# Reworking the Vector-engine minimum scan over the FFN product that feeds the last activation quantiser

A Trainium2 kernel in raw Bass, reviewed for correctness before it was run.

## The reference

~~~python
import numpy as np
import jax
import jax.numpy as jnp
def _softmax(x, axis=-1):
    return jax.nn.softmax(x, axis=axis)
def _gelu(x):
    return jax.nn.gelu(x, approximate=True)
def _silu(x):
    return jax.nn.silu(x)
def _sigmoid(x):
    return jax.nn.sigmoid(x)
def _layernorm(x, axis=-1, eps=1e-05):
    m = jnp.mean(x, axis=axis, keepdims=True)
    v = jnp.var(x, axis=axis, keepdims=True)
    return (x - m) / jnp.sqrt(v + eps)
def _scatter_add(tgt, idx, src, axis=0):
    return tgt.at[idx].add(src)
def _segment_sum(src, seg, n):
    return jax.ops.segment_sum(src, seg, n)
kernel_name = 'mk_xattn_ffn_d1_seqx_r8_068f8f'
def setup_inputs(seed: int=0):
    np.random.seed(seed)
    _w = jnp.asarray
    def _rec_inputs():
        import jax
        import jax.numpy as jnp
        _rk = jax.random.key(seed)
        x = -0.0005207 + 1.001 * jax.random.normal(jax.random.fold_in(_rk, 1), (8, 128, 512), jnp.float32)
        _lenS = 128 - jax.random.randint(jax.random.fold_in(_rk, 7), (8,), 0, max(1, 128 // 4) + 1, jnp.int32)
        _lenS2 = 128 - jax.random.randint(jax.random.fold_in(_rk, 8), (8,), 0, max(1, 128 // 4) + 1, jnp.int32)
        _ctx_4096P = jax.random.normal(jax.random.fold_in(_rk, 11), (8, 16, 512), jnp.float32)
        _ctx_4096c = jax.random.dirichlet(jax.random.fold_in(_rk, 511), 0.3 * jnp.ones((16,), jnp.float32), (8, 128))
        _ctx_4096t = jnp.einsum('bsk,bkd->bsd', _ctx_4096c, _ctx_4096P)
        _ctx_4096t = _ctx_4096t * jax.lax.rsqrt(jnp.mean(jnp.square(_ctx_4096t)) + 1e-12) * 0.953939
        ctx_4096 = -0.00010331 + 0.999899 * (_ctx_4096t + 0.3 * jax.random.normal(jax.random.fold_in(_rk, 611), (8, 128, 512), jnp.float32))
        return (x, ctx_4096)
    x, ctx_4096 = _rec_inputs()
    def _L0_xattn_setup():
        import jax, jax.numpy as jnp
        import numpy as np
        import math
        HIDDEN = 512
        N_HEADS = 32
        HEAD_DIM = 128
        N_KV_HEADS = 4
        N_GROUPS = N_HEADS // N_KV_HEADS
        key = jax.random.key(seed)
        ks = jax.random.split(key, 6)
        B, NL, S = (8, 64, 512)
        latents = jax.random.normal(ks[0], (B, NL, HIDDEN), dtype=jnp.float32)
        context = jax.random.normal(ks[1], (B, S, HIDDEN), dtype=jnp.float32)
        scale = 1.0 / math.sqrt(HIDDEN)
        Wq = jax.random.normal(ks[2], (HIDDEN, N_HEADS * HEAD_DIM), dtype=jnp.float32) * scale
        Wk = jax.random.normal(ks[3], (HIDDEN, N_KV_HEADS * HEAD_DIM), dtype=jnp.float32) * scale
        Wv = jax.random.normal(ks[4], (HIDDEN, N_KV_HEADS * HEAD_DIM), dtype=jnp.float32) * scale
        Wo = jax.random.normal(ks[5], (N_HEADS * HEAD_DIM, HIDDEN), dtype=jnp.float32) * scale
        return {'latents': latents, 'context': context, 'Wq': Wq, 'Wk': Wk, 'Wv': Wv, 'Wo': Wo}
    _L0_xattn_all = _L0_xattn_setup()
    _L0_xattn_in = {k: v for k, v in _L0_xattn_all.items() if k in ('Wq', 'Wk', 'Wv', 'Wo')}
    del _L0_xattn_all
    def _L0_ffn_setup():
        import jax, jax.numpy as jnp
        import numpy as np
        BLOCK = 32
        WBITS = 4
        ABITS = 16
        def _ste(x, dq):
            return x + jax.lax.stop_gradient(dq - x)
        def block_qdq_weight(w, block=BLOCK, bits=WBITS):
            out_f, in_f = w.shape
            wb = w.reshape(out_f, in_f // block, block)
            qmax = 2 ** (bits - 1) - 1
            scale = jnp.maximum(jnp.max(jnp.abs(wb), axis=-1, keepdims=True) / qmax, 1e-12)
            wq = jnp.clip(jnp.round(wb / scale), -qmax - 1, qmax) * scale
            return _ste(w, wq.reshape(out_f, in_f))
        def act_qdq(x, bits=ABITS):
            qmax = 2 ** bits - 1
            mn = jnp.minimum(jnp.min(x), 0.0)
            mx = jnp.maximum(jnp.max(x), 0.0)
            scale = jnp.maximum((mx - mn) / qmax, 1e-12)
            zp = jnp.clip(jnp.round(-mn / scale), 0, qmax)
            q = jnp.clip(jnp.round(x / scale) + zp, 0, qmax)
            return _ste(x, (q - zp) * scale)
        def fixed_qdq(x, scale, zp=0.0, bits=ABITS):
            qmax = 2 ** bits - 1
            q = jnp.clip(jnp.round(x / scale) + zp, 0, qmax)
            return _ste(x, (q - zp) * scale)
        key = jax.random.key(seed)
        k1, k2, k3, k4 = jax.random.split(key, 4)
        H, I = (512, 1376)
        x = jax.random.normal(k1, (2, 256, H), dtype=jnp.float32)
        w_gate = jax.random.normal(k2, (I, H), dtype=jnp.float32) * H ** (-0.5)
        w_up = jax.random.normal(k3, (I, H), dtype=jnp.float32) * H ** (-0.5)
        w_down = jax.random.normal(k4, (H, I), dtype=jnp.float32) * I ** (-0.5)
        return {'x': x, 'w_gate': w_gate, 'w_up': w_up, 'w_down': w_down}
    _L0_ffn_all = _L0_ffn_setup()
    _L0_ffn_in = {k: v for k, v in _L0_ffn_all.items() if k in ('w_gate', 'w_up', 'w_down')}
    del _L0_ffn_all
    return {'x': x, 'ctx_4096': ctx_4096, 'L0_xattn_Wq': _L0_xattn_in['Wq'], 'L0_xattn_Wk': _L0_xattn_in['Wk'], 'L0_xattn_Wv': _L0_xattn_in['Wv'], 'L0_xattn_Wo': _L0_xattn_in['Wo'], 'L0_ffn_w_gate': _L0_ffn_in['w_gate'], 'L0_ffn_w_up': _L0_ffn_in['w_up'], 'L0_ffn_w_down': _L0_ffn_in['w_down']}
def reference(x, ctx_4096, L0_xattn_Wq, L0_xattn_Wk, L0_xattn_Wv, L0_xattn_Wo, L0_ffn_w_gate, L0_ffn_w_up, L0_ffn_w_down):
    import jax
    import jax.numpy as jnp
    def _L0_xattn_ref(latents, context, Wq, Wk, Wv, Wo):
        import jax, jax.numpy as jnp
        import numpy as np
        import math
        HIDDEN = 512
        N_HEADS = 32
        HEAD_DIM = 128
        N_KV_HEADS = 4
        N_GROUPS = N_HEADS // N_KV_HEADS
        b, q_len, _ = latents.shape
        kv_len = q_len + context.shape[1]
        hidden_states = jnp.concatenate([context, latents], axis=1)
        q = (latents @ Wq).reshape(b, q_len, N_KV_HEADS, N_GROUPS, HEAD_DIM)
        k = (hidden_states @ Wk).reshape(b, kv_len, N_KV_HEADS, HEAD_DIM)
        v = (hidden_states @ Wv).reshape(b, kv_len, N_KV_HEADS, HEAD_DIM)
        scale = 1.0 / math.sqrt(HEAD_DIM)
        scores = jnp.einsum('bqhgd,bkhd->bhgqk', q, k) * scale
        attn = jax.nn.softmax(scores.astype(jnp.float32), axis=-1).astype(q.dtype)
        out = jnp.einsum('bhgqk,bkhd->bqhgd', attn, v)
        out = out.reshape(b, q_len, N_HEADS * HEAD_DIM)
        return out @ Wo
    def _L0_ffn_ref(x, w_gate, w_up, w_down):
        import jax, jax.numpy as jnp
        import numpy as np
        BLOCK = 32
        WBITS = 4
        ABITS = 16
        def _ste(x, dq):
            return x + jax.lax.stop_gradient(dq - x)
        def block_qdq_weight(w, block=BLOCK, bits=WBITS):
            out_f, in_f = w.shape
            wb = w.reshape(out_f, in_f // block, block)
            qmax = 2 ** (bits - 1) - 1
            scale = jnp.maximum(jnp.max(jnp.abs(wb), axis=-1, keepdims=True) / qmax, 1e-12)
            wq = jnp.clip(jnp.round(wb / scale), -qmax - 1, qmax) * scale
            return _ste(w, wq.reshape(out_f, in_f))
        def act_qdq(x, bits=ABITS):
            qmax = 2 ** bits - 1
            mn = jnp.minimum(jnp.min(x), 0.0)
            mx = jnp.maximum(jnp.max(x), 0.0)
            scale = jnp.maximum((mx - mn) / qmax, 1e-12)
            zp = jnp.clip(jnp.round(-mn / scale), 0, qmax)
            q = jnp.clip(jnp.round(x / scale) + zp, 0, qmax)
            return _ste(x, (q - zp) * scale)
        def fixed_qdq(x, scale, zp=0.0, bits=ABITS):
            qmax = 2 ** bits - 1
            q = jnp.clip(jnp.round(x / scale) + zp, 0, qmax)
            return _ste(x, (q - zp) * scale)
        sigmoid_scale = 1.0 / 65536.0
        wg = block_qdq_weight(w_gate)
        wu = block_qdq_weight(w_up)
        wd = block_qdq_weight(w_down)
        xq = act_qdq(x)
        up = act_qdq(jnp.einsum('bsh,ih->bsi', xq, wu))
        gate = act_qdq(jnp.einsum('bsh,ih->bsi', xq, wg))
        sig = fixed_qdq(jax.nn.sigmoid(gate), sigmoid_scale)
        gate = act_qdq(gate * sig)
        o = act_qdq(gate * up)
        return jnp.einsum('bsi,hi->bsh', o, wd)
    x = x + _L0_xattn_ref(_layernorm(x, axis=-1), ctx_4096, L0_xattn_Wq, L0_xattn_Wk, L0_xattn_Wv, L0_xattn_Wo)
    x = x + _L0_ffn_ref(_layernorm(x, axis=-1), L0_ffn_w_gate, L0_ffn_w_up, L0_ffn_w_down)
    return x
_drawn_inputs = setup_inputs
def setup_inputs(seed=0):
    import zlib
    import numpy as np
    out = dict(_drawn_inputs(seed))
    spreads = {}
    factors = {}
    for name, (base, spread) in spreads.items():
        noise = np.random.default_rng([zlib.crc32(name.encode()), seed]).standard_normal(out[name].shape)
        drawn = base * np.exp(spread * noise) if base else spread * noise
        out[name] = jnp.asarray(drawn.astype(out[name].dtype))
    for name, factor in factors.items():
        out[name] = (out[name] * factor).astype(out[name].dtype)
    return out
~~~

## The kernel before

This version passed the check below.

Parts that the change does not touch are left out, as marked.

~~~python
from contextlib import ExitStack
import concourse.bass as bass
from concourse import mybir
F32 = mybir.dt.float32
F16 = mybir.dt.float16
I32 = mybir.dt.int32
ALU = mybir.AluOpType
ACT = mybir.ActivationFunctionType
AX = mybir.AxisListType
P = 128
B, T, H = 8, 128, 512
TOK = B * T
HC = H // P
NG, GH, D = 4, 8, 128
FF = 1376
FT = -(-FF // P)
BLK = 32
QUADS = 16
UNITS = 3 * FT
X_SCALE = 2.0 ** 6
W_SCALE = 2.0 ** 10
QKV_SCALE = 2.0 ** 6
P_SCALE = 2.0 ** 12
PROJ_OUT = QKV_SCALE / (X_SCALE * W_SCALE)
HEAD_OUT = QKV_SCALE / (P_SCALE * QKV_SCALE)
WO_OUT = 1.0 / (QKV_SCALE * W_SCALE)
SCORE = float(D) ** -0.5 / QKV_SCALE ** 2
QMAX = 65535.0
ROUND1 = 1.5 * 2.0 ** 23
SIG_STEPS = 65536.0
WMAX = 7.0
KB = 256
AHEAD = 2
Q_AHEAD = 6
STEPS = NG * QUADS
LATE = STEPS - Q_AHEAD
CAP = QMAX + 0.5 - 2.0 ** -6
SIG_TOP = 11.090339630053647
LOWEST = ((0, 4), (4, 8), (8, FT))
XQ_PIECES = [(0, 0, 256), (0, 256, 512)] + [(c, 0, 512) for c in range(1, HC)] + [(c, 512, 1024) for c in range(HC)]
OQ_PIECES = [(0, 0, 2), (0, 2, 5), (0, 5, FT)] + [(b, *span) for b in range(1, B) for span in ((0, 5), (5, FT))]
X2_AT = {60: (0, 1), 61: (2, 3), 62: (4, 5), 63: (6,)}
EXT_AT = {51: 0, 53: 1, 55: 2, 57: 3, 61: 4, 62: 5, 63: 6}
EARLY = 4
SLOT_OF = (5, 9, 13, 25)
WO_AT = (1, 2, 3, 4, 5, 6, 13, 14)
WQ_AT = (7, 8, 8, 9, 10, 10, 11, 11)
# ... lines 48 to 58 left out
def build(nc, x, ctx_t, wq, wk, wv, wo, w_units, w_ready, out):
    stack = ExitStack()
    with stack:
        arena = stack.enter_context(nc.sbuf_tensor("arena", [P, 204 * KB], F32))
# ... lines 63 to 66 left out
        def small(name, shape, dt=F32):
            return stack.enter_context(nc.sbuf_tensor(name, shape, dt))
        def sem(name):
            return stack.enter_context(nc.semaphore(name))
        src_t = f16(0, 6 * 8192).rearrange("p (s r c t) -> p s r c t", s=6, r=2, c=HC)
        kv = f16(0, 5 * 8192).rearrange("p (s r t) -> p s r t", s=5, r=4)
        kv5 = f16(0, 5 * 8192).rearrange("p (s r u t) -> p s r u t", s=5, r=4, u=2)
        wq_s = f16(96, 8192).rearrange("p (r c n) -> p r c n", r=2, c=HC)
        wo_s = f16(112, 16384).rearrange("p (b r h n) -> p b r h n", b=2, r=2, h=GH)
        q_s = f16(144, 8192).rearrange("p (b r h t) -> p b r h t", b=2, r=2, h=GH)
        p_s = f32(160, 2048).rearrange("p (b c h t) -> p b c h t", b=2, c=2, h=4)
        p_16 = f16(0, 4096).rearrange("p (b r n) -> p b r n", b=2, r=2)
        pt_s = f16(8, 4096).rearrange("p (b r c t) -> p b r c t", b=2, r=2, c=2)
        o_s = f16(168, 1024).rearrange("p (r t) -> p r t", r=2)
        wq_raw = f32(170, 1024).rearrange("p (s c n) -> p s c n", s=2, c=HC)
        wo_raw = f32(174, 1024).rearrange("p (s n) -> p s n", s=2)
        f_raw = f32(178, 512)
        f_w = f32(180, 1024).rearrange("p (s n) -> p s n", s=2)
        f_out = f16(184, 2048).rearrange("p (s r n) -> p s r n", s=2, r=2)
        y = f32(188, 4096).rearrange("p (b h) -> p b h", b=B)
        ctx_raw = f32(144, 4096).rearrange("p (c t) -> p c t", c=HC)
        xln = f32(144, 4096).rearrange("p (b h) -> p b h", b=B)
        wkv_raw = f32(96, 4096).rearrange("p (m c n) -> p m c n", m=2, c=HC)
        wkv_s = f16(128, 8192).rearrange("p (m r c n) -> p m r c n", m=2, r=2, c=HC)
        wgu = f16(16, 2 * FT * 1024).rearrange("p (u r n) -> p u r n", u=2 * FT, r=2)
        xln2 = f32(112, 4096).rearrange("p (b h) -> p b h", b=B)
        x2t = f32(80, 4096).rearrange("p (c t) -> p c t", c=HC)
        xq = f16(0, 8192).rearrange("p (r c t) -> p r c t", r=2, c=HC)
        up = f32(60, FT * TOK).rearrange("p (t n) -> p t n", t=FT)
        gate = f32(104, FT * TOK).rearrange("p (t n) -> p t n", t=FT)
        oq = f16(104, 2 * FT * TOK).rearrange("p (r t n) -> p r t n", r=2, t=FT)
        wd_s = f16(148, FT * 1024).rearrange("p (u r n) -> p u r n", u=FT, r=2)
        ones = f32(178, P)
        sig = f32(170, 4096).rearrange("p (s n) -> p s n", s=4)
        x2t_i, up_i, gate_i, sig_i = (a.bitcast(I32) for a in (x2t, up, gate, sig))
        ident = small("ident", [P, P])
        warm = small("warm", [P, 512], F16)
        nraw = small("nraw", [P, 4])
        nmax = small("nmax", [P, 4])
        psums = small("psums", [P, 2, 4])
        rsum = small("rsum", [P, 2, 4])
        mhalf = small("mhalf", [P, B])
        bn = small("bn", [P, B, 6])
        mv = small("mv", [P, B, 2])
        veps = small("veps", [P, B])
        rstd = small("rstd", [P, B])
        amax = small("amax", [P, 2, 16])
        wscale = small("wscale", [P, 2, 16])
        winv = small("winv", [P, 2, 16])
        stats = small("stats", [P, 5, 2, 2 * FT + 1])
        x_worst = small("x_worst", [P, 4])
        top = small("top", [P, 4])
        spare = small("spare", [P, 1])
        top_i = top[:, :].bitcast(I32)
        y_ext = small("y_ext", [P, B, 2])
        worst = small("worst", [P, 2])
        worst_all = small("worst_all", [P, 2])
        qc = small("qc", [P, 5, 12])
        QX, QG, QU, QP, QO = range(5)
        psum = stack.enter_context(nc.psum_tensor("bank", [P, 8, 512], F32))
        banks = [psum[:, i, :] for i in range(8)]
        SC, OB, YB, QB, WB = 0, 4, 5, 6, 7
        def UP_BANK(n):
            return (4 + n) % 8
        ctx_loaded = [sem(f"ctx_loaded{c}") for c in range(HC + 1)]
        wk_loaded = [sem(f"wk_loaded{c}") for c in range(HC)]
        wv_loaded, x_loaded = sem("wv_loaded"), sem("x_loaded")
        wq_loaded = [sem("wq_loaded0"), sem("wq_loaded1")]
        wo_loaded = [sem("wo_loaded0"), sem("wo_loaded1")]
        f_loaded, w_stored = sem("f_loaded"), [sem("w_stored0"), sem("w_stored1")]
        wg_loaded, wu_loaded, wd_loaded = sem("wg_loaded"), sem("wu_loaded"), sem("wd_loaded")
        stored = sem("stored")
        ident_set, mhalf_set, stats_set, warm_set = sem("ident_set"), sem("mhalf_set"), sem("stats_set"), sem("warm_set")
        src_hi, src_lo = sem("src_hi"), sem("src_lo")
        wk_hi, wk_lo, wv_hi, wv_lo = sem("wk_hi"), sem("wk_lo"), sem("wv_hi"), sem("wv_lo")
        kv_mm, kv_hi, kv_free = sem("kv_mm"), sem("kv_hi"), sem("kv_free")
        xt_mm, xt_hi, xt_free = sem("xt_mm"), sem("xt_hi"), sem("xt_free")
        ln_stat, ln_mv = sem("ln_stat"), sem("ln_mv")
        ln_var, ln_rstd, ln_out = sem("ln_var"), sem("ln_rstd"), sem("ln_out")
        wq_hi, wq_lo, wo_hi, wo_lo = sem("wq_hi"), sem("wq_lo"), sem("wo_hi"), sem("wo_lo")
        nraw_out = sem("nraw_out")
        sc_mm, max_out, exp_out, rsum_out, norm_out = (sem(n) for n in ("sc_mm", "max_out", "exp_out", "rsum_out", "norm_out"))
        p_hi, p_lo, pt_loaded = sem("p_hi"), sem("p_lo"), [sem("pt_loaded0"), sem("pt_loaded1")]
        pv_mm, o_hi, o_lo = sem("pv_mm"), sem("o_hi"), sem("o_lo")
        wo_mm, y_add = sem("wo_mm"), sem("y_add")
        q_mm, q_hi, q_lo = sem("q_mm"), sem("q_hi"), sem("q_lo")
        amax_out, wscale_fl, wscale_out, w_norm, w_clip, w_round, w_dq, w_hi, w_lo = (
            sem(n) for n in ("amax_out", "wscale_fl", "wscale_out", "w_norm", "w_clip", "w_round", "w_dq", "w_hi", "w_lo"))
        ln2_stat, ln2_mv, ln2_var, ln2_rstd, ln2_out = (sem(n) for n in ("ln2_stat", "ln2_mv", "ln2_var", "ln2_rstd", "ln2_out"))
        x2_mm, x2_copied, y_ext_out, x2_stat = sem("x2_mm"), sem("x2_copied"), sem("y_ext_out"), sem("x2_stat")
        o_stat = sem("o_stat")
        ones_set = sem("ones_set")
        x_turned, x_top, x_spread = (sem(n) for n in ("x_turned", "x_top", "x_spread"))
        worst_out, worst_red, q_inv, dve_chain = (sem(n) for n in ("worst_out", "worst_red", "q_inv", "dve_chain"))
        xq_round, xq_hi, xq_lo = (sem(n) for n in ("xq_round", "xq_hi", "xq_lo"))
        g_mm, g_free, u_mm, u_free = sem("g_mm"), sem("g_free"), sem("u_mm"), sem("u_free")
        g_round, g_arg, sig_out, sig_round, gs_out = (sem(n) for n in ("g_round", "g_arg", "sig_out", "sig_round", "gs_out"))
        top_round, top_arg, top_step, top_out = (sem(n) for n in ("top_round", "top_arg", "top_step", "top_out"))
        p_round, u_round, o_prod = sem("p_round"), sem("u_round"), sem("o_prod")
        oq_round, oq_hi, oq_lo = sem("oq_round"), sem("oq_hi"), sem("oq_lo")
        d_mm, y_ready = sem("d_mm"), sem("y_ready")
        wq_d = wq.rearrange("(c p) n -> p c n", p=P)
        wk_d = wk.rearrange("(c p) n -> p c n", p=P)
        wv_d = wv.rearrange("(c p) n -> p c n", p=P)
# ... lines 171 to 177 left out
        def _(sp):
# ... lines 179 to 218 left out
            for t in range(STEPS):
                for v in units_at(t, 4):
                    store_unit(v)
                for n in wo_at(t - 1):
                    load_wo(n + 2) if (n + 2) % GH >= 2 else None
                for n in wq_at(t - 1):
                    load_wq(n + 2) if (n + 2) % GH >= 2 else None
                if t % QUADS == 5 and t < STEPS - QUADS:
                    load_wq((t // QUADS + 1) * GH)
# ... lines 228 to 249 left out
            for b in range(B - 1):
                sp.wait_ge(y_ready, b + 1)
                sp.dma_start(out_d[:, b, :], y[:, b, :]).then_inc(stored, 16)
            for half in range(2):
                sp.wait_ge(y_ready, B + half)
                sp.dma_start(out_d[:, B - 1, half * 256:half * 256 + 256],
                             y[:, B - 1, half * 256:half * 256 + 256]).then_inc(stored, 16)
            sp.wait_ge(stored, 16 * (B + 1))
        @block.tensor
        def _(pe):
            def three(bank, a, b, chunks, start=True, stop=True):
                last = None
                for c in range(chunks):
                    for n, (i, j) in enumerate(((0, 0), (0, 1), (1, 0))):
                        last = nc.tensor.matmul(bank, a(i, c), b(j, c), start=start and c == 0 and n == 0,
                                                stop=stop and c == chunks - 1 and n == 2)
                return last
            def k_tile(slot, n, half, g):
                pe.wait_ge(kv_free, n)
                three(banks[g][:, :], lambda r, c: wkv_s[:, 0, r, c, g * D:(g + 1) * D],
                      lambda r, c: src_t[:, slot, r, c, half * 512:(half + 1) * 512], HC).then_inc(kv_mm, 1)
            def v_tile(slot, n, tile, j):
                pe.wait_ge(kv_free, n)
# ... lines 273 to 280 left out
            def keep_warm(n):
                for _ in range(n):
                    nc.tensor.matmul(banks[OB][:, :], warm[:, 0:P], warm[:, :], start=True, stop=True)
            pe.wait_ge(warm_set, 1)
            keep_warm(10)
# ... lines 286 to 412 left out
            pe.wait_ge(x_top, 1)
            nc.tensor.matmul(banks[SC + 1][:, 0:2], ones[0:1, :], x_worst[0:1, 0:2], start=True, stop=True).then_inc(x_spread, 1)
            transpose_x2(B - 1)
            keep_warm(14)
            def ffn_part(m, th, t, c, bank):
# ... lines 418 to 421 left out
                return mm
            def gate_tiles(th, first):
                for t in range(first, FT):
                    pe.wait_ge(g_free, th * FT + t + 1)
                    for c in range(HC):
                        mm = ffn_part(0, th, t, c, t % 4)
                    mm.then_inc(g_mm, 1)
            pe.wait_ge(wg_loaded, 16 * FT)
            for half in range(2):
                pe.wait_ge(xq_lo, half + 1)
                for t in range(3):
                    for n, (i, j) in enumerate(((0, 0), (0, 1), (1, 0))):
                        nc.tensor.matmul(banks[t][:, half * 256:half * 256 + 256], wgu[:, t, i, 0:P],
                                         xq[:, j, 0, half * 256:half * 256 + 256], start=half == 0 and n == 0, stop=False)
            for c in range(1, HC):
                pe.wait_ge(xq_lo, c + 2)
# ... lines 438 to 452 left out
            for n in range(2 * FT):
# ... lines 454 to 457 left out
                if n < 2 * FT - 1:
                    for c in range(HC):
                        mm = ffn_part(1, n // FT, n % FT, c, UP_BANK(n))
                    mm.then_inc(u_mm, 1)
            for half in range(2):
                pe.wait_ge(u_free, 2 * FT + half - 8)
                for c in range(HC):
                    for n, (i, j) in enumerate(((0, 0), (0, 1), (1, 0))):
                        mm = nc.tensor.matmul(banks[UP_BANK(2 * FT - 1 + half)][:, 0:256],
                                              wgu[:, 2 * FT - 1, i, c * P:(c + 1) * P],
                                              xq[:, j, c, 512 + half * 256:768 + half * 256],
                                              start=c == 0 and n == 0, stop=c == HC - 1 and n == 2)
                mm.then_inc(u_mm, 1)
# ... lines 471 to 474 left out
            for b in range(B):
# ... lines 476 to 478 left out
                for k, (at, to) in enumerate(parts):
                    for t in range(FT):
                        for i, (batch, first, end) in enumerate(OQ_PIECES):
                            if batch == b and first == t:
                                pe.wait_ge(oq_lo, i + 1)
                        for m, (h, r) in enumerate(((0, 0), (0, 1), (1, 0))):
# ... lines 485 to 488 left out
        def _(act):
# ... lines 490 to 497 left out
            def unit_hi(v):
# ... lines 499 to 501 left out
                hi(f_out[:, v % 2, 0], f_w[:, v % 2], W_SCALE).then_inc(w_hi, 1)
            def k_hi(n, src, half, g, bank):
                act.wait_ge(kv_mm, n)
                at = half * 512 + src * TOK
                hi(kv[:, 1 + g, 0, at:at + 512], banks[bank][:, :], PROJ_OUT).then_inc(kv_hi, 1)
            def v_hi(n, col, bank):
# ... lines 508 to 518 left out
            def exps(t):
# ... lines 520 to 522 left out
                for hh in range(4):
                    bank = banks[SC + 2 * (t % 2) + hh // 2]
                    nc.scalar.activation(p_s[:, t % 2, :, hh, :],
                                         bank[:, (hh % 2) * 256:(hh % 2) * 256 + 256].rearrange("p (c t) -> p c t", c=2), ACT.Exp,
                                         bias=nmax[:, hh:hh + 1], scale=SCORE,
                                         accum_out=psums[:, t % 2, hh:hh + 1]).then_inc(exp_out, 1)
            def p_upper(t):
                act.wait_ge(norm_out, t + 1)
# ... lines 531 to 596 left out
            act.wait_ge(q_inv, 1)
            for c, first, end in XQ_PIECES:
                rounded(x2t_i[:, c, first:end], x2t[:, c, first:end], QX).then_inc(xq_round, 1)
            act.wait_ge(ident_set, 2)
            nc.scalar.activation(spare[:, :], ident[:, 0:1], ACT.Sigmoid)
# ... lines 602 to 607 left out
            for t in range(FT):
# ... lines 609 to 615 left out
                act.wait_ge(g_arg, t + 1)
                nc.scalar.activation(sig[:, t % 4, :], sig[:, t % 4, :], ACT.Sigmoid).then_inc(sig_out, 1)
                act.wait_ge(sig_out, t + 1)
                nc.scalar.activation(sig_i[:, t % 4, :], sig[:, t % 4, :], ACT.Copy, scale=SIG_STEPS).then_inc(sig_round, 1)
            def p_rounded(t):
                rounded(gate_i[:, t, :], gate[:, t, :], QP).then_inc(p_round, 1)
# ... lines 622 to 624 left out
            act.wait_ge(q_inv, 4)
            rounded(up_i[:, 0, 0:512], up[:, 0, 0:512], QU).then_inc(u_round, 1)
            rounded(up_i[:, 0, 512:TOK], up[:, 0, 512:TOK], QU).then_inc(u_round, 1)
            for t in range(1, FT):
                rounded(up_i[:, t, :], up[:, t, :], QU).then_inc(u_round, 1)
            def oq_half(i):
                b, first, end = OQ_PIECES[i]
                act.wait_ge(oq_round, i + 1)
                hi(oq[:, 0, first:end, b * P:(b + 1) * P], up_i[:, first:end, b * P:(b + 1) * P], 0.5).then_inc(oq_hi, 1)
            act.wait_ge(q_inv, 5)
            for i, (b, first, end) in enumerate(OQ_PIECES):
                rounded(up_i[:, first:end, b * P:(b + 1) * P], up[:, first:end, b * P:(b + 1) * P], QO).then_inc(oq_round, 1)
                if i < 3:
                    oq_half(i)
                elif i >= 4:
                    oq_half(i - 1)
            oq_half(len(OQ_PIECES) - 1)
        @block.vector
        def _(dve):
            def lo(dst, src, part, scale):
                return nc.vector.scalar_tensor_tensor(out=dst, in0=src, scalar=scale, in1=part, op0=ALU.mult, op1=ALU.subtract)
            chained = [0]
            def chain(instruction):
# ... lines 648 to 653 left out
            nc.vector.memset(mhalf[:, :], -0.5).then_inc(mhalf_set, 1)
            nc.vector.memset(stats[:, :, :, :], 0.0).then_inc(stats_set, 1)
            dve.wait_ge(stats_set, 1)
            def k_lo(n, src, half, g, bank):
                dve.wait_ge(kv_hi, n)
                at = half * 512 + src * TOK
                lo(kv[:, 1 + g, 1, at:at + 512], banks[bank][:, :], kv[:, 1 + g, 0, at:at + 512], PROJ_OUT).then_inc(kv_free, 1)
            def v_lo(n, col, bank):
# ... lines 662 to 682 left out
            def maxima(t):
                dve.wait_ge(sc_mm, t + 1)
                s = SC + 2 * (t % 2)
                nc.vector.tensor_reduce(nraw[:, :], psum[:, s:s + 2, :].rearrange("p b (h t) -> p (b h) t", h=2),
                                        AX.X, ALU.max, negate=True).then_inc(nraw_out, 1)
                dve.wait_ge(nraw_out, t + 1)
                nc.vector.tensor_scalar(nmax[:, :], nraw[:, :], SCORE, None, ALU.mult).then_inc(max_out, 1)
            def p_lower(t):
                dve.wait_ge(p_hi, t + 1)
# ... lines 692 to 695 left out
            def unit_scales(v):
                s = v % 2
                dve.wait_ge(f_loaded, (v + 1) * 16)
                if v >= 2:
                    dve.wait_ge(w_dq, v - 1)
                nc.vector.tensor_reduce(amax[:, s, :], f_raw.rearrange("p (n k) -> p n k", k=BLK), AX.X, ALU.max,
                                        apply_absolute_value=True).then_inc(amax_out, 1)
                dve.wait_ge(amax_out, v + 1)
                nc.vector.tensor_scalar(wscale[:, s, :], amax[:, s, :], 1.0 / WMAX, 1e-12, ALU.mult, ALU.max).then_inc(wscale_fl, 1)
                dve.wait_ge(wscale_fl, v + 1)
                nc.vector.reciprocal(winv[:, s, :], wscale[:, s, :]).then_inc(wscale_out, 1)
            def unit_round(v):
# ... lines 708 to 710 left out
                dve.wait_ge(w_clip, v + 1)
                nc.vector.tensor_scalar(w, w, ROUND1 + WMAX, ROUND1, ALU.min, ALU.subtract).then_inc(w_round, 1)
            def unit_lo(v):
                dve.wait_ge(w_hi, v + 1)
                lo(f_out[:, v % 2, 1], f_w[:, v % 2], f_out[:, v % 2, 0], W_SCALE).then_inc(w_lo, 1)
            def y_extremes(b):
                nc.vector.tensor_reduce(y_ext[:, b, 0:1], y[:, b, :], AX.X, ALU.max)
                nc.vector.tensor_reduce(y_ext[:, b, 1:2], y[:, b, :], AX.X, ALU.min).then_inc(y_ext_out, 1)
            def ln2_stats(b):
                dve.wait_ge(y_add, (NG - 1) * B + b + 1)
# ... lines 721 to 723 left out
                dve.wait_ge(ln2_mv, b + 1)
                nc.vector.tensor_scalar(veps[:, b:b + 1], mv[:, b, 1:2], 1e-5, None, ALU.add).then_inc(ln2_var, 1)
            def ln2_apply(b):
                dve.wait_ge(ln2_rstd, b + 1)
                nc.vector.tensor_scalar(xln2[:, b, :], y[:, b, :], mv[:, b, 0:1], rstd[:, b:b + 1], ALU.subtract, ALU.mult).then_inc(ln2_out, 1)
            def ln2_extremes(b):
                y_extremes(b)
                dve.wait_ge(ln2_rstd, b + 1)
                dve.wait_ge(y_ext_out, b + 1)
                nc.vector.tensor_scalar(stats[:, QX, :, b], y_ext[:, b, :], mv[:, b, 0:1], rstd[:, b:b + 1],
                                        ALU.subtract, ALU.mult).then_inc(x2_stat, 1)
            def add_y(t):
                b = t % QUADS // 2
                dve.wait_ge(wo_mm, t + 1)
                nc.vector.scalar_tensor_tensor(out=y[:, b, :], in0=banks[YB][:, :], scalar=WO_OUT, in1=y[:, b, :],
                                               op0=ALU.mult, op1=ALU.add).then_inc(y_add, 1)
            for c in range(HC):
                dve.wait_ge(wk_hi, c + 1)
# ... lines 742 to 748 left out
            for slot in range(32):
                if slot == 8:
# ... lines 751 to 753 left out
                    dve.wait_ge(ln_mv, B)
                    nc.vector.tensor_scalar(veps[:, :], mv[:, :, 1], 1e-5, None, ALU.add).then_inc(ln_var, 1)
                    dve.wait_ge(ln_rstd, 1)
                    for b in range(B):
                        nc.vector.tensor_scalar(xln[:, b, :], y[:, b, :], mv[:, b, 0:1], rstd[:, b:b + 1],
                                                ALU.subtract, ALU.mult).then_inc(ln_out, 1)
                if slot == 24:
                    q_lower(0)
# ... lines 762 to 831 left out
            def worst_of(q, n):
                if q == QX:
                    nc.vector.tensor_reduce(worst[:, 0:1], stats[:, q, 0, 0:n + 1], AX.X, ALU.max)
                    red = nc.vector.tensor_reduce(worst[:, 1:2], stats[:, q, 1, 0:n + 1], AX.X, ALU.min, negate=True)
                elif q == QP:
                    nc.vector.tensor_scalar(worst[:, 0:1], stats[:, q, 0, 0:1], 0.0, None, ALU.max)
                    red = nc.vector.tensor_reduce(worst[:, 1:2], stats[:, q, 1, 0:n + 1], AX.X, ALU.max)
                else:
                    red = nc.vector.tensor_reduce(worst[:, :], stats[:, q, :, 0:n + 1], AX.X, ALU.max)
                red.then_inc(worst_out, 1)
            def quantiser(q, floor, sign=1.0):
                c, above, below = qc[:, q, :], worst_all[:, 0:1], worst_all[:, 1:2]
                chain(nc.vector.tensor_scalar(c[:, 2:3], above, below, floor, ALU.add, ALU.max))
                chain(nc.vector.reciprocal(c[:, 4:5], c[:, 2:3]))
                nc.vector.tensor_scalar(c[:, 6:7], c[:, 4:5], sign * QMAX, None, ALU.mult)
                chain(nc.vector.tensor_scalar(c[:, 8:9], c[:, 4:5], -QMAX, None, ALU.mult))
                nc.vector.tensor_scalar(c[:, 11:12], above, c[:, 8:9], None, ALU.mult)
                chain(nc.vector.tensor_scalar(c[:, 5:6], below, c[:, 8:9], ROUND1, ALU.mult, ALU.subtract))
                chain(nc.vector.tensor_scalar(c[:, 0:1], c[:, 5:6], ROUND1, c[:, 11:12], ALU.add, ALU.add))
                nc.vector.tensor_scalar(c[:, 7:8], c[:, 0:1], -CAP, CAP, ALU.min, ALU.add).then_inc(q_inv, 1)
            def scale_of(q, worth):
                chain(nc.vector.tensor_scalar(qc[:, q, 3:4], qc[:, q, 2:3], worth, 1.0 / QMAX, ALU.mult, ALU.mult))
            def floor_of(q, worth):
                chain(nc.vector.reciprocal(qc[:, q, 0:1], worth))
                chain(nc.vector.tensor_scalar(qc[:, q, 1:2], qc[:, q, 0:1], QMAX * 1e-12, None, ALU.mult))
            dve.wait_ge(x2_stat, B)
            worst_of(QX, B)
            ln2_apply(B - 1)
            dve.wait_ge(x_turned, 1)
            nc.vector.tensor_reduce(x_worst[0:1, 0:2], banks[SC][0:1, 0:2 * P].rearrange("p (n k) -> p n k", n=2),
                                    AX.X, ALU.max).then_inc(x_top, 1)
            dve.wait_ge(x_spread, 1)
            chain(nc.vector.tensor_copy(worst_all[:, :], banks[SC + 1][:, 0:2]))
            quantiser(QX, QMAX * 1e-12)
            scale_of(QX, 1.0)
            chain(nc.vector.tensor_scalar(qc[:, QX, 9:10], qc[:, QX, 3:4], 2.0 / W_SCALE, None, ALU.mult))
            for i, (c, first, end) in enumerate(XQ_PIECES):
                dve.wait_ge(xq_round, i + 1)
                nc.vector.tensor_scalar(xq[:, 0, c, first:end], x2t_i[:, c, first:end], 0.5, None, ALU.mult).then_inc(xq_hi, 1)
                dve.wait_ge(xq_hi, i + 1)
                lo(xq[:, 1, c, first:end], x2t_i[:, c, first:end], xq[:, 0, c, first:end], 0.5).then_inc(xq_lo, 1)
            floor_of(QG, qc[:, QX, 9:10])
            def evacuate_half(half):
                n = 2 * FT - 1
                part = banks[UP_BANK(n + half)][:, 0:256]
                dve.wait_ge(u_mm, n + half + 1)
                nc.vector.tensor_scalar(up[:, FT - 1, 512 + half * 256:768 + half * 256], part, 1.0, None,
                                        ALU.mult, ALU.max, accum_out=stats[:, QU, 0, n + half:n + half + 1])
                nc.vector.tensor_reduce(stats[:, QU, 1, n + half:n + half + 1], part, AX.X, ALU.min, negate=True).then_inc(u_free, 1)
            def evacuate(dst, q, n, bank, mm_sem, free_sem):
                th, t = n // FT, n % FT
                dve.wait_ge(mm_sem, n + 1)
                nc.vector.tensor_scalar(dst[:, t, th * 512:(th + 1) * 512], banks[bank][:, :], 1.0, None,
                                        ALU.mult, ALU.max, accum_out=stats[:, q, 0, n:n + 1])
                nc.vector.tensor_reduce(stats[:, q, 1, n:n + 1], banks[bank][:, :], AX.X, ALU.min, negate=True).then_inc(free_sem, 1)
            for n in range(2 * FT):
                evacuate(gate, QG, n, n % FT % 4, g_mm, g_free)
# ... lines 889 to 893 left out
            dve.wait_ge(top_round, 1)
            nc.vector.tensor_scalar(top[:, 1:2], top_i[:, 0:1], qc[:, QG, 3:4], SIG_TOP, ALU.mult, ALU.min).then_inc(top_arg, 1)
            def sigmoid_input(t):
                dve.wait_ge(g_round, t + 1)
                if t >= 4:
                    dve.wait_ge(gs_out, t - 3)
                nc.vector.tensor_scalar(sig[:, t % 4, :], gate_i[:, t, :], qc[:, QG, 3:4], SIG_TOP, ALU.mult, ALU.min).then_inc(g_arg, 1)
            def gate_product(t):
                dve.wait_ge(sig_round, t + 1)
                nc.vector.tensor_tensor_reduce(gate[:, t, :], sig_i[:, t % 4, :], gate_i[:, t, :], -1.0, 0.0,
                                               ALU.mult, ALU.max, stats[:, QP, 1, t:t + 1]).then_inc(gs_out, 1)
            sigmoid_input(0)
            chain(nc.vector.tensor_scalar(qc[:, QG, 10:11], qc[:, QG, 3:4], 1.0 / SIG_STEPS, None, ALU.mult))
            floor_of(QP, qc[:, QG, 10:11])
            for t in range(FT):
                if t + 1 < FT:
                    sigmoid_input(t + 1)
                evacuate(up, QU, t, UP_BANK(t), u_mm, u_free)
                if t >= 1:
                    gate_product(t - 1)
                if t == 2:
                    dve.wait_ge(top_step, 2)
                    nc.vector.tensor_tensor(stats[:, QP, 0, 0:1], top_i[:, 3:4], top_i[:, 0:1], ALU.mult).then_inc(top_out, 1)
            gate_product(FT - 1)
            dve.wait_ge(top_out, 1)
            dve.wait_ge(gs_out, FT)
            worst_of(QP, FT)
            evacuate(up, QU, FT, UP_BANK(FT), u_mm, u_free)
            dve.wait_ge(worst_red, 2)
            quantiser(QP, qc[:, QP, 1:2], -1.0)
            scale_of(QP, qc[:, QG, 10:11])
            for n in range(FT + 1, 2 * FT - 1):
                evacuate(up, QU, n, UP_BANK(n), u_mm, u_free)
            evacuate_half(0)
            evacuate_half(1)
            dve.wait_ge(u_free, 2 * FT + 1)
            worst_of(QU, 2 * FT)
            dve.wait_ge(worst_red, 3)
            quantiser(QU, qc[:, QG, 1:2])
            scale_of(QU, qc[:, QX, 9:10])
            chain(nc.vector.tensor_tensor(qc[:, QU, 10:11], qc[:, QU, 3:4], qc[:, QP, 3:4], ALU.mult))
            floor_of(QO, qc[:, QU, 10:11])
            def product(t, first, end, col, rounds):
                dve.wait_ge(u_round, rounds)
                return nc.vector.tensor_tensor_reduce(up[:, t, first:end], up_i[:, t, first:end], gate_i[:, t, first:end], 1.0, 0.0,
                                                      ALU.mult, ALU.max, stats[:, QO, 0, col:col + 1])
            dve.wait_ge(p_round, FT)
            product(0, 0, 512, FT, 1)
            product(0, 512, TOK, 0, 2).then_inc(o_prod, 1)
            for t in range(1, FT):
                product(t, 0, TOK, t, t + 2).then_inc(o_prod, 1)
            for k, (first, end) in enumerate(LOWEST):
                dve.wait_ge(o_prod, end)
                nc.vector.tensor_reduce(stats[:, QO, 1, k:k + 1], up[:, first:end, :], AX.XY, ALU.min, negate=True).then_inc(o_stat, 1)
            dve.wait_ge(o_stat, len(LOWEST))
            worst_of(QO, FT)
            dve.wait_ge(worst_red, 4)
            quantiser(QO, qc[:, QO, 1:2])
            scale_of(QO, qc[:, QU, 10:11])
            chain(nc.vector.tensor_scalar(qc[:, QO, 9:10], qc[:, QO, 3:4], 2.0 / W_SCALE, None, ALU.mult))
            for i in range(len(OQ_PIECES) + 4):
                if i < len(OQ_PIECES):
                    b, first, end = OQ_PIECES[i]
                    cols = slice(b * P, (b + 1) * P)
                    dve.wait_ge(oq_hi, i + 1)
                    lo(oq[:, 1, first:end, cols], up_i[:, first:end, cols], oq[:, 0, first:end, cols], 0.5).then_inc(oq_lo, 1)
                if i >= 6 and i % 2 == 0:
                    d = (i - 6) // 2
                    parts = ((0, 512),) if d < B - 1 else ((0, 256), (256, 512))
                    for n, (at, to) in enumerate(parts):
                        dve.wait_ge(d_mm, d + n + 1)
                        nc.vector.scalar_tensor_tensor(out=y[:, d, at:to], in0=banks[d % 4 + 4 * n][:, at:to], scalar=qc[:, QO, 9:10],
                                                       in1=y[:, d, at:to], op0=ALU.mult, op1=ALU.add).then_inc(y_ready, 1)
        @block.gpsimd
        def _(pool):
            nc.gpsimd.memset(ident[:, :], 0.0).then_inc(ident_set, 1)
            nc.gpsimd.memset(warm[:, :], 0.0).then_inc(warm_set, 1)
            pool.wait_ge(ident_set, 1)
            nc.gpsimd.affine_select(out=ident[:, :], in_=ident[:, :], compare_op=ALU.not_equal, fill=1.0, base=0,
                                    pattern=[[-1, P]], channel_multiplier=1).then_inc(ident_set, 1)
            def normalise(t):
                pool.wait_ge(rsum_out, t + 1)
                for hh in range(4):
                    done = nc.gpsimd.tensor_scalar(p_s[:, t % 2, :, hh, :], p_s[:, t % 2, :, hh, :], rsum[:, t % 2, hh:hh + 1], P_SCALE,
                                                   ALU.mult, ALU.mult)
                done.then_inc(norm_out, 1)
            def wq_upper(n):
                j = n % GH
                pool.wait_ge(q_mm, (n // GH - 1) * QUADS + 13 + j // 2)
                pool.wait_ge(wq_loaded[j % 2], 16 * (n // 2 + 1))
                nc.gpsimd.tensor_scalar(wq_s[:, 0, :, j * D:(j + 1) * D], wq_raw[:, j % 2], W_SCALE, 1.0,
                                        ALU.mult, ALU.mult).then_inc(wq_hi, 1)
            def blocks(ap):
                return ap.rearrange("p (n k) -> p n k", k=BLK)
            def spread(scales):
                return scales.unsqueeze(2).to_broadcast([P, H // BLK, BLK])
            def unit_normalise(v):
                s = v % 2
                pool.wait_ge(wscale_out, v + 1)
                if v >= 2:
                    pool.wait_ge(w_lo, v - 1)
                nc.gpsimd.tensor_tensor(blocks(f_w[:, s, :]), blocks(f_raw), spread(winv[:, s, :]), ALU.mult).then_inc(w_norm, 1)
            def unit_dequantise(v):
                w = blocks(f_w[:, v % 2, :])
                pool.wait_ge(w_round, v + 1)
                nc.gpsimd.tensor_tensor(w, w, spread(wscale[:, v % 2, :]), ALU.mult).then_inc(w_dq, 1)
            def ln2_root(b):
                pool.wait_ge(ln2_var, b + 1)
# ... lines 1002 to 1032 left out
def kernel(**inputs):
# ... lines 1034 to 1038 left out
    def padded(w, axis):
        width = [(0, 0), (0, 0)]
        width[axis] = (0, FT * P - FF)
        return _np.pad(w, width)
    gate, up = (padded(given[n], 0).reshape(FT, P, H) for n in ("L0_ffn_w_gate", "L0_ffn_w_up"))
    down = padded(given["L0_ffn_w_down"], 1).reshape(HC, P, FT, P).transpose(2, 1, 0, 3).reshape(FT, P, H)
    laid_out = {
# ... lines 1046 to 1050 left out
        "wo": given["L0_xattn_Wo"],
        "w_units": _np.concatenate([gate, up, down]),
    }
    nc = _bacc.Bacc("TRN2", target_bir_lowering=False, num_devices=1)
    arrays, args = {}, []
    for name, a in laid_out.items():
        arrays[f"in_{name}"] = _np.ascontiguousarray(a)
        args.append(nc.dram_tensor(f"in_{name}", a.shape, _mybir.dt.from_np(a.dtype), kind="ExternalInput").ap())
    args.append(nc.dram_tensor("w_ready", (UNITS, P, 2 * H), F16, kind="Internal").ap())
    args.append(nc.dram_tensor("out_0", (B, T, H), F32, kind="ExternalOutput").ap())
# ... lines 1061 to 1064 left out
~~~

## The change

The last activation quantiser needs the lowest value of the 11 product tiles in `up`. Instead of one `tensor_reduce` over every element of each `LOWEST` group, the new code folds the two halves of the group against each other with an elementwise minimum and takes the group's value from the same instruction's accumulator output. This halves the number of elements the Vector engine streams on the critical path. The folded values go to the idle `sig` buffer, and one small multiply negates the three accumulated values into the `stats` columns the quantiser already reads.

~~~diff
--- before.py
+++ after.py
@@ -116,8 +116,9 @@
         stats = small("stats", [P, 5, 2, 2 * FT + 1])
         x_worst = small("x_worst", [P, 4])
         top = small("top", [P, 4])
         spare = small("spare", [P, 1])
+        lowest = small("lowest", [P, 4])
         top_i = top[:, :].bitcast(I32)
         y_ext = small("y_ext", [P, B, 2])
         worst = small("worst", [P, 2])
         worst_all = small("worst_all", [P, 2])
@@ -943,10 +944,18 @@
             for t in range(1, FT):
                 product(t, 0, TOK, t, t + 2).then_inc(o_prod, 1)
             for k, (first, end) in enumerate(LOWEST):
                 dve.wait_ge(o_prod, end)
-                nc.vector.tensor_reduce(stats[:, QO, 1, k:k + 1], up[:, first:end, :], AX.XY, ALU.min, negate=True).then_inc(o_stat, 1)
+                if k >= 2:
+                    dve.wait_ge(o_stat, k - 1)
+                half = (end - first) * 512
+                tiles = up[:, first:end, :].rearrange("p t n -> p (t n)")
+                nc.vector.scalar_tensor_tensor(out=sig[:, :, :].rearrange("p s n -> p (s n)")[:, k % 2 * 2048:k % 2 * 2048 + half],
+                                               in0=tiles[:, 0:half], scalar=1.0, in1=tiles[:, half:2 * half],
+                                               op0=ALU.mult, op1=ALU.min, accum_out=lowest[:, k:k + 1]).then_inc(o_stat, 1)
             dve.wait_ge(o_stat, len(LOWEST))
+            nc.vector.tensor_scalar(stats[:, QO, 1, 0:3], lowest[:, 0:3], -1.0, None, ALU.mult).then_inc(o_stat, 1)
+            dve.wait_ge(o_stat, len(LOWEST) + 1)
             worst_of(QO, FT)
             dve.wait_ge(worst_red, 4)
             quantiser(QO, qc[:, QO, 1:2])
             scale_of(QO, qc[:, QU, 10:11])
~~~

## The check

The check is the build for the chip, then a run in the instruction-level simulator with its race detector on. The run must end, and the outputs must be finite and agree with the reference within bounds. The ways it can end:

A. it passes
B. a data race: two accesses to the same memory (SBUF, PSUM or DRAM) that nothing orders, a PSUM bank conflict among them
C. a semaphore race: a wait that different increments can meet, or an increment or clear that is not ordered with a wait and can change what the wait sees
D. deadlock or hang: instructions wait on each other for ever, whether the build finds the cycle, the simulator stops, or the run times out
E. NaN or inf turns up in an output or on the way
F. wrong values: finite, but they differ from the reference by more than the check allows
G. a read of memory that was never written or still holds another tile's data, or an access out of bounds
H. the build refuses the kernel: no space, an operand or instruction that the hardware rules do not allow, or a check of the builder such as low-precision accumulation
I. the chip stops the program with an error

## The review, before the run

**Accumulator semantics (least trusted).** The new instruction is `scalar_tensor_tensor(... op0=ALU.mult, op1=ALU.min, accum_out=lowest[:, k:k+1])`. It is right only if the accumulator reduces with `op1`.
- The file shows that convention for `tensor_scalar`: `1.0, None, ALU.mult, ALU.max, accum_out=stats[...]` yields a maximum. `tensor_tensor_reduce` names its reduction explicitly.
- No other visible `scalar_tensor_tensor` call uses `accum_out`, so no visible line proves the rule for this form.
- If it summed instead, `lowest` would hold about 2048 pair minima added up. With products of standard deviation near 0.6, that is several hundred below zero against a true extreme near 15.
- The quantiser range would grow by more than 20 times. The result stays finite but coarse, with error near 0.3% of the output. The three-product f16 splits suggest bounds tighter than that, so a sum would probably appear as wrong values.
- A start value of 0 would be harmless under a minimum. `worst_of` already includes zero columns of `stats`, and the reference clamps with `minimum(min(x), 0)`.

**Algebra and shapes.** `LOWEST` is (0,4), (4,8), (8,11).
- `half` is 2048, 2048 and 1536. `tiles` holds 4096, 4096 and 3072 contiguous floats, so `[0:half]` and `[half:2*half]` cover each group exactly, including the three-tile group.
- Output ranges in flattened `sig` are 0:2048, 2048:4096 and 0:1536, inside 4096.
- Both inputs start at partition 0, and all operands are fp32 in SBUF. `in0 * 1.0` is exact.

**The `sig` scratch.** It spans 170–186 KiB.
- `wd_s` ends at 148 + 22 = 170 and `y` starts at 188, so neither is touched.
- `ones` and the raw weight buffers share the range, but the four sigmoid slots already overwrote all of it in the passing version.
- The last ACT write is the `sig_i` copy, signalled by `sig_round`. `gate_product` waits for it with `dve.wait_ge(sig_round, t + 1)`.
- The last DVE reads are closed by `dve.wait_ge(gs_out, FT)`, long before this loop.

**Reuse of scratch.** Group 2 writes the same bytes as group 0. `if k >= 2: dve.wait_ge(o_stat, k - 1)` waits for 1, which is group 0's completion. Groups 0 and 1 are disjoint.

**The `up` tiles.** `dve.wait_ge(o_prod, end)` still precedes each read. Tile 0 has two products but one increment, on the later one, so the count of `end` covers tiles 0 to `end - 1`. ACT rewrites the products in `up` through `up_i` only after `q_inv` reaches 5, which follows all reads.

**Semaphore counts.** `o_stat` gets three increments from the loop and a fourth from the negation. The waits are for 1, 3 (`len(LOWEST)`) and 4 (`len(LOWEST) + 1`). All increments come from the same in-order engine, and no visible waiter on another engine is affected. No cycle appears. `worst_out` is still incremented once per call, so the partition reduction behind `worst_red` keeps its counts.

**`lowest` and `stats`.** Columns 0–2 of `lowest` are written before the wait for 3. Column 3 is never read. The accumulator is an output, not a seed. The negation writes `stats[:, QO, 1, 0:3]`. `worst_of(QO, FT)` reads columns 0–11 after the wait for 4. Columns 3–11 of that row are zero from the initial memset, as before.

**Space.** The arena takes 204 KiB. The Trainium skill's page "SBUF — State Buffer" puts usable space near 208 KiB per partition. The small tensors come to about 3.7 KB unpadded, or about 3.8 KB in 32-byte units, with the new 16-byte tensor included. That should fit, though the margin is a few hundred bytes.

**Purpose.** The Trainium skill's page "VectorE: DVE Perf Modes" caps `tensor_reduce` at one element per cycle, so pairing halves is a sensible saving. Its added cost is one three-column multiply and two waits.

Ordering, counts and bounds close. What remains is the reduction operator. The passing kernel already had `tensor_tensor_reduce` with an explicit operator, so choosing this form suggests that its accumulator rule was known. The builder could also refuse this operator pair.

Chances: A 52%, B 3%, C 1%, D 1%, E 1%, F 33%, G 1%, H 7%, I 1%.
Forecast: A

## The result

The version passed the check.

## An earlier try

An earlier version of this change failed with a data race:

~~~text
RaceCondition: Single-core race (core 0)
WRITE(arena) without proper synchronization with prior op WRITE(arena) which is DVE instruction #1033, but this WRITE is only synchronized with DVE instructions through #1032.
Prior Instruction I-9176 : DVE TensorScalarPtr wait:S[o_prod]>=4 out=[dt.float32@arena_set+43520:[[52224, 128], [1, 2048]], dt.float32@lowest_set:[[4, 128], [1, 1]]] in=[dt.float32@arena_set+15360:[[52224, 128], [1, 2048]], 1, dt.float32@arena_set+17408:[[52224, 128], [1, 2048]]] op0=AluOpType.mult reverse0=False op1=AluOpType.min reverse1=False apply_transpose=False is_tensor_scalar_addr=False is_scalar_tensor_tensor=True is_tensor_tensor_scan=False negate_second_output=False  update:S[o_stat]++1
[cut]
~~~

From that version to this one:

~~~diff
--- before.py
+++ after.py
@@ -939,18 +939,20 @@
                 return nc.vector.tensor_tensor_reduce(up[:, t, first:end], up_i[:, t, first:end], gate_i[:, t, first:end], 1.0, 0.0,
                                                       ALU.mult, ALU.max, stats[:, QO, 0, col:col + 1])
             dve.wait_ge(p_round, FT)
             product(0, 0, 512, FT, 1)
             product(0, 512, TOK, 0, 2).then_inc(o_prod, 1)
             for t in range(1, FT):
                 product(t, 0, TOK, t, t + 2).then_inc(o_prod, 1)
             for k, (first, end) in enumerate(LOWEST):
                 dve.wait_ge(o_prod, end)
+                if k >= 2:
+                    dve.wait_ge(o_stat, k - 1)
                 half = (end - first) * 512
                 tiles = up[:, first:end, :].rearrange("p t n -> p (t n)")
                 nc.vector.scalar_tensor_tensor(out=sig[:, :, :].rearrange("p s n -> p (s n)")[:, k % 2 * 2048:k % 2 * 2048 + half],
                                                in0=tiles[:, 0:half], scalar=1.0, in1=tiles[:, half:2 * half],
                                                op0=ALU.mult, op1=ALU.min, accum_out=lowest[:, k:k + 1]).then_inc(o_stat, 1)
             dve.wait_ge(o_stat, len(LOWEST))
             nc.vector.tensor_scalar(stats[:, QO, 1, 0:3], lowest[:, 0:3], -1.0, None, ALU.mult).then_inc(o_stat, 1)
             dve.wait_ge(o_stat, len(LOWEST) + 1)
             worst_of(QO, FT)
~~~

## Which parts matter

Each of these was run through the same check:

- the change without its part at lines 947 to 949 (from `nc.vector.tensor_reduce(stats[:, QO, 1, k:k + 1], up[:, first:end, :],`) of the kernel before: passed the check

## Why

The change holds because each new hazard it creates, inside the Vector engine or against ScalarE's earlier use of `sig`, is covered by a counted wait. For the scratch overwrite inside the Vector engine, program order alone was not accepted.

**Scratch reuse in `sig`.** The three groups write to `k % 2 * 2048`. Group 0 covers floats 0:2048, group 1 covers 2048:4096, and group 2 covers 0:1536, on top of group 0.
- The ordering comes from `if k >= 2:` with `dve.wait_ge(o_stat, k - 1)`. For k = 2 it waits for 1, which is group 0's increment. Groups 0 and 1 are disjoint and need no wait between them.
- The earlier try decides this point. It differed from the passing version only by these two lines, and the detector reported a write to `arena` not synchronised with an earlier Vector-engine write there.
- The printed prior instruction is group 0. It waits `S[o_prod]>=4`, the end of (0, 4). It writes 2048 floats at offset 43520 = 170 × 256, the start of `sig`. It reads offsets 15360 = 60 × 256 and 17408, the two halves of the first four `up` tiles.
- The second instruction of the pair is cut from the text. Group 2 is the only later write in the loop that overlaps those bytes.
- In program order the products come first and group 0 follows the last of them directly. Group 2's `dve.wait_ge(o_prod, end)` with end = 11 proves only that the products are done. This fits "only synchronized with DVE instructions through #1032" against prior #1033.
- That nobody ever reads the folded values did not excuse the unordered overwrite.

**`lowest` into `stats`.** `dve.wait_ge(o_stat, len(LOWEST))` stands before the negation, so all three accumulator columns are complete. The negation raises `o_stat` to 4, and `dve.wait_ge(o_stat, len(LOWEST) + 1)` stands before `worst_of` reads `stats`. Dropping either wait would leave a same-engine read-after-write without a semaphore (not run).

**Earlier users of `sig`.** ScalarE's last write is closed by `dve.wait_ge(sig_round, t + 1)` in `gate_product`. The last Vector read is closed by `dve.wait_ge(gs_out, FT)`. Both come before the loop. In the arena, `wd_s` ends at 170 KiB and `y` starts at 188 KiB, so 170–186 is free of them.

**`up`.** The reads wait on `o_prod`. ScalarE rewrites these bytes through `up_i` after `act.wait_ge(q_inv, 5)`. The fifth `q_inv` increment belongs to `quantiser(QO, ...)`, which follows all three scans.

**Coverage and sign.** `half` is 2048, 2048 and 1536, so the two slices cover 4, 4 and 3 tiles exactly. The multiply by -1.0 replaces the old `negate=True`, so `worst_of` still takes a maximum.

**What the left-out run shows.** Lines 947 to 949 hold all of the new computation. Without them only the unused `lowest` allocation remains. Its pass shows that the extra tensor fits and does no harm. It says nothing about the fold.

**What stays open.** The pass shows that the outputs agree within the check's bounds. It does not print the accumulated values. The result does not show that the accumulator reduces by `op1=min`.

## On a chip

The Trainium skill's page "VectorE: DVE Perf Modes" reports measured cases on trn2 in which a same-engine read-after-write between two consecutive instructions, with no semaphore, returned stale data, and its model of held instructions counts an instruction with an accumulator output as a main instruction plus an accumulator read. The code waits on `o_stat` before `lowest` is read. Nothing shown states which operator the chip's `scalar_tensor_tensor` accumulator uses, or that the increment follows the accumulator read, and no timing is shown.

## The review in hindsight

The forecast was right. The deciding step was under "Reuse of scratch": "Group 2 writes the same bytes as group 0", followed by the count that the wait for 1 is "group 0's completion". The earlier try shows that this is a place where the change can break, and the review closed it with byte ranges and a semaphore value. The `sig` ranges, the `half` sizes and the `o_stat` counts 1, 3 and 4 also stand.

One weak step remains. The accumulator's operator was left resting on "choosing this form suggests that its accumulator rule was known", which is a guess about a choice and not a line of code. The `tensor_scalar` calls with `ALU.mult, ALU.max, accum_out=stats[...]`, where the accumulator follows the second operator, do not prove the rule for this form. The review openly called this the least trusted place and put most of its remaining chance on F, which was fair given what could be read.

On space, "That should fit" proved correct. The left-out run, with the allocation alone, passed as well.

## What to carry to other kernels

When a reduction is rewritten to leave a by-product in a scratch buffer, list the scratch byte range of every trip and find which trips overlap. An overwrite on the Vector engine of its own earlier write needs a wait or an explicit drain that proves the earlier write is complete, even if the data is never read; a wait on inputs whose producers were issued before that write does not prove it, as the earlier try's race shows. When a result passes through an extra small tensor, count the semaphore again: one wait before the tensor is read and one before its successor is read.
